# A change to a kernel

A Trainium2 kernel in Tile for eight cores. Each change is traced through the code before it is run; then its result is given, and at the end why.

## The inputs

From the reference program:

~~~python
kernel_name = 'mk_seq_preln_d1_jaxref_r4_3fe075'
~~~

The reference program's inputs, by name, type and shape, before any split over the cores:

~~~text
L0_attn_inputs: bfloat16 [16, 512, 256]
L0_attn_W_qkv: bfloat16 [256, 4096]
L0_attn_W_out: bfloat16 [2048, 256]
L0_ffn_U1: bfloat16 [256, 64]
L0_ffn_V1: bfloat16 [64, 1024]
L0_ffn_b1: bfloat16 [1024]
L0_ffn_U2: bfloat16 [1024, 64]
L0_ffn_V2: bfloat16 [64, 256]
L0_ffn_b2: bfloat16 [256]
~~~

## The kernel

This version passes the check below.

~~~python
import math
import numpy as np
import concourse.bass as bass
import concourse.tile as tile
from concourse import mybir
from concourse.libnrt import PhysicalAddress
from concourse.replica_groups import get_dma_mask_from_physical, logical_to_physical_core_id
FP = mybir.dt.float32
BF = mybir.dt.bfloat16
ACT = mybir.ActivationFunctionType
ALU = mybir.AluOpType
NB, S, D = 2, 512, 256
NH, NKV, HD = 32, 16, 64
NG = 8
EPS = 1e-5
def input_shard_spec():
    return {"L0_attn_inputs": (("core_a", "core_b", "hbm"), None, None)}
def _slopes():
    base = 2.0 ** (-(2.0 ** (-(math.log2(NH) - 3))))
    return (base ** np.arange(1, NH + 1, dtype=np.float32)).astype(np.float32)
def kernel(tc: tile.TileContext, ins: dict, outs: list) -> None:
    nc = tc.nc
    x_in = ins["L0_attn_inputs"]
    wqkv = ins["L0_attn_W_qkv"]
    wout = ins["L0_attn_W_out"]
    out = outs[0]
    slopes = _slopes()
    p = np.arange(128, dtype=np.float32)
    bias_np = np.zeros((128, NH * 4), np.float32)
    for h in range(NH):
        for d in range(4):
            bias_np[:, h * 4 + d] = slopes[h] * (p - 56.0 - 128.0 * d)
    bias_dr = nc.inline_tensor(bias_np, name="alibi_bias_tab")
    cst_dr = nc.inline_tensor(np.eye(128, dtype=np.float32), name="const_tab")
    from contextlib import ExitStack
    with ExitStack() as es:
        cpool = es.enter_context(tc.tile_pool(name="cpool", bufs=1))
        wpool = es.enter_context(tc.tile_pool(name="wpool", bufs=1))
        qkpool = es.enter_context(tc.tile_pool(name="qkpool", bufs=3))
        apool = es.enter_context(tc.tile_pool(name="apool", bufs=1))
        spool = es.enter_context(tc.tile_pool(name="spool", bufs=2))
        ppool = es.enter_context(tc.tile_pool(name="ppool", bufs=4))
        fpool = es.enter_context(tc.tile_pool(name="fpool", bufs=2))
        ps_sc = es.enter_context(tc.tile_pool(name="ps_sc", bufs=2, space=bass.MemoryType.PSUM))
        ps_r = es.enter_context(tc.tile_pool(name="ps_r", bufs=4, space=bass.MemoryType.PSUM))
        x_sb = cpool.tile([128, 8, D], BF, name="x_sb")
        for b in range(2):
            eng = (nc.sync, nc.scalar)[b]
            eng.dma_start(out=x_sb[:, b * 4 : b * 4 + 4, :], in_=x_in[b, :, :].rearrange("(t p) d -> p t d", p=128))
        ident = cpool.tile([128, 128], BF, name="ident")
        nc.gpsimd.dma_start(out=ident[:], in_=cst_dr[:, :])
        btab = cpool.tile([128, NH * 4], FP, name="btab")
        nc.gpsimd.dma_start(out=btab[:], in_=bias_dr[:, :])
        nhalf = cpool.tile([128, 8], FP, name="nhalf")
        nc.gpsimd.memset(nhalf[:], -0.5)
        wq = wpool.tile([128, 4, 2048], BF, name="wq", offset=0)
        wk = wpool.tile([128, 4, 1024], BF, name="wk", offset=16384)
        wv = wpool.tile([128, 4, 1024], BF, name="wv", offset=24576)
        def load_w(dst, n0, n1, c0, eng):
            for half in range(2):
                eng.dma_start(
                    out=dst[64 * half : 64 * half + 64, :, n0:n1],
                    in_=wqkv[:, c0 + n0 : c0 + n1].rearrange("(c p) n -> p c n", p=64),
                )
        load_w(wk, 0, 256, 2048, nc.scalar)
        load_w(wq, 0, 256, 0, nc.sync)
        load_w(wv, 0, 256, 3072, nc.scalar)
        load_w(wq, 256, 2048, 0, nc.sync)
        load_w(wk, 256, 1024, 2048, nc.sync)
        load_w(wv, 256, 1024, 3072, nc.sync)
        wo = cpool.tile([128, 24, D], BF, name="wo")
        for half in range(2):
            nc.sync.dma_start(
                out=wo[64 * half : 64 * half + 64, :, :], in_=wout[0 : 24 * HD, :].rearrange("(h p) n -> p h n", p=64)
            )
        wo2 = cpool.tile([128, 2, 2, D], BF, name="wo2")
        for gg in range(2):
            for s in range(2):
                r0 = (24 + 4 * gg + 2 * s) * HD
                nc.sync.dma_start(
                    out=wo2[64 * s : 64 * s + 64, gg, :, :], in_=wout[r0 : r0 + 2 * HD, :].rearrange("(r p) n -> p r n", p=64)
                )
        u1 = cpool.tile([128, 2, 64], BF, name="u1")
        nc.sync.dma_start(out=u1[:], in_=ins["L0_ffn_U1"][:, :].rearrange("(k p) r -> p k r", p=128))
        v1 = cpool.tile([65, 1024], BF, name="v1")
        nc.sync.dma_start(out=v1[0:64, :], in_=ins["L0_ffn_V1"][:, :])
        nc.sync.dma_start(out=v1[64:65, :], in_=ins["L0_ffn_b1"][:].rearrange("(o n) -> o n", o=1))
        u2 = cpool.tile([128, 8, 64], BF, name="u2")
        nc.sync.dma_start(out=u2[:], in_=ins["L0_ffn_U2"][:, :].rearrange("(f p) r -> p f r", p=128))
        v2 = cpool.tile([65, D], BF, name="v2")
        nc.sync.dma_start(out=v2[0:64, :], in_=ins["L0_ffn_V2"][:, :])
        nc.sync.dma_start(out=v2[64:65, :], in_=ins["L0_ffn_b2"][:].rearrange("(o n) -> o n", o=1))
        def ln_stats(src, ntile, tag):
            mv = spool.tile([128, ntile, 2], FP, name="mv_" + tag)
            for i in range(ntile):
                st = spool.tile([128, 6], FP, name="st_" + tag)
                nc.vector.bn_stats(out=st[:], in_=src(i))
                nc.vector.bn_aggr(out=mv[:, i, :], in_=st[:])
            rs = spool.tile([128, ntile], FP, name="rs_" + tag)
            ve = spool.tile([128, ntile], FP, name="ve_" + tag)
            nc.vector.tensor_scalar(out=ve[:], in0=mv[:, :, 1], scalar1=EPS, scalar2=None, op0=ALU.add)
            nc.gpsimd.tensor_tensor(out=rs[:], in0=ve[:], in1=nhalf[:, 0:ntile], op=ALU.pow)
            return mv, rs
        def ln_apply(src, ntile, dst, mv, rs):
            for i in range(ntile):
                nc.vector.tensor_scalar(
                    out=dst(i), in0=src(i), scalar1=mv[:, i, 0:1], scalar2=rs[:, i : i + 1],
                    op0=ALU.subtract, op1=ALU.mult,
                )
        def ln(src, ntile, dst, tag):
            ln_apply(src, ntile, dst, *ln_stats(src, ntile, tag))
        xn = cpool.tile([128, 8, D], BF, name="xn")
        xnT = cpool.tile([128, 4, S], BF, name="xnT")
        pt1 = [ps_r.tile([128, 2, S], BF, name="pt%d" % i, tag="rot") for i in range(2)]
        for b in range(2):
            ln(lambda i: x_sb[:, b * 4 + i, :], 4, lambda i: xn[:, b * 4 + i, :], "ln1")
            lo, hi = 64 * b, 64 * b + 64
            for t in range(4):
                for c in range(4):
                    nc.tensor.transpose(
                        out=pt1[c // 2][lo:hi, c % 2, t * 128 : (t + 1) * 128],
                        in_=xn[:, b * 4 + t, c * 64 : c * 64 + 64], identity=ident,
                    )
        nc.vector.tensor_copy(out=xnT[:, 0:2, :], in_=pt1[0][:])
        nc.scalar.copy(out=xnT[:, 2:4, :], in_=pt1[1][:])
        qk, vt, wg = {}, {}, {}
        def reorder(g, lo_eng, hi_eng):
            t = qkpool.tile([128, 4, 3, 2, 64], BF, name="wg", tag="wg", bufs=2)
            wg[g] = t
            kv = wk[64:128, :, g * 128 : (g + 1) * 128].rearrange("p c (s n) -> p c s n", n=64)
            for s in range(2):
                hi_eng(out=t[64:128, :, 2, s, :], in_=kv[:, :, 1 - s, :])
            for s in range(2):
                w = wq[:, :, g * 256 + s * 128 : g * 256 + s * 128 + 128].rearrange("p c (r n) -> p c r n", n=64)
                lo_eng(out=t[0:64, :, 0:2, s, :], in_=w[0:64])
                hi_eng(out=t[64:128, :, 0:2, 1 - s, :], in_=w[64:128])
        def proj_qk(g, r):
            if g not in qk:
                qk[g] = qkpool.tile([128, 3, 2, S], BF, name="qk", tag="qk")
            pb = [ps_r.tile([128, S], FP, name="pqk%d" % i, tag="rot") for i in range(2)]
            def step(c0, c1):
                for c in range(c0, c1):
                    for hf in range(2):
                        lo, hi = 64 * hf, 64 * hf + 64
                        if r == 2 and hf == 0:
                            w = wk[lo:hi, c, g * 128 : (g + 1) * 128]
                        else:
                            w = wg[g][lo:hi, c, r, :, :].rearrange("p s n -> p (s n)")
                        nc.tensor.matmul(pb[hf][:], lhsT=w, rhs=xnT[lo:hi, c, :], start=(c == 0), stop=(c == 3))
            step(0, 2)
            yield
            step(2, 4)
            for hf in range(2):
                eng = nc.scalar.copy if g == 0 and hf == 1 and r != 1 else nc.vector.tensor_copy
                eng(out=qk[g][:, r, hf, :], in_=pb[hf][:])
            yield
        def proj_v(g):
            vt[g] = qkpool.tile([128, 2, 4, 2, 65], BF, name="vt", tag="vt", bufs=4)
            nc.gpsimd.memset(vt[g][:, :, :, :, 64:65], 1.0)
            pb = [ps_r.tile([128, 4, 128], FP, name="pv%d" % i, tag="rot") for i in range(2)]
            def step(t0, t1):
                for t in range(t0, t1):
                    for c in range(4):
                        for hf in range(2):
                            lo, hi = 64 * hf, 64 * hf + 64
                            nc.tensor.matmul(
                                pb[hf][:, t, :], lhsT=xnT[lo:hi, c, t * 128 : (t + 1) * 128],
                                rhs=wv[lo:hi, c, g * 128 : (g + 1) * 128], start=(c == 0), stop=(c == 3),
                            )
            step(0, 2)
            yield
            step(2, 4)
            for hf in range(2):
                nc.vector.tensor_copy(
                    out=vt[g][:, hf, :, :, 0:64], in_=pb[hf][:].rearrange("p t (a n) -> p t a n", n=64)
                )
            yield
        def proj(g):
            yield from proj_qk(g, 2)
            yield from proj_qk(g, 0)
            yield from proj_qk(g, 1)
            yield from proj_v(g)
        def layout(i0, i1):
            spans, idx, o = {}, {}, 0
            for d in range(4):
                js = [j for j in range(4) if i0 <= j + d < i1]
                spans[d] = (o, js)
                for j in js:
                    idx[(j, j + d)] = o
                    o += 1
            return spans, idx
        PIECES = {"full": (0, 4, ((0,), (1,), (2, 3))), "lo": (0, 2, ((0, 1),)), "hi": (2, 4, ((0, 2), (1, 3)))}
        def scores(pt, spec, piece):
            i0, i1, tiles = PIECES[piece]
            spans, _ = layout(i0, i1)
            same = spec[0][3] == spec[1][3]
            for dl in tiles:
                sc = ps_sc.tile([128, 2, S], FP, name="sc", tag="sc")
                off = 0
                parts = []
                for d in dl:
                    o, js = spans[d]
                    for k, j in enumerate(js):
                        for hf in range(2):
                            lo, hi = 64 * hf, 64 * hf + 64
                            g, r, sl, h = spec[hf]
                            nc.tensor.matmul(
                                sc[:, hf, off + k * 128 : off + (k + 1) * 128],
                                lhsT=qk[g][lo:hi, 2, sl, j * 128 : (j + 1) * 128],
                                rhs=qk[g][lo:hi, r, sl, (j + d) * 128 : (j + d + 1) * 128],
                                start=True, stop=True,
                            )
                    parts.append((d, off, o, len(js)))
                    off += len(js) * 128
                for d, po, o, n in parts:
                    for hs in ((slice(0, 2),) if same else (slice(0, 1), slice(1, 2))):
                        h = spec[hs.start][3]
                        nc.scalar.activation(
                            out=pt[:, hs, o : o + n, :],
                            in_=sc[:, hs, po : po + n * 128].rearrange("p s (j q) -> p s j q", q=128),
                            func=ACT.Exp, bias=btab[:, h * 4 + d : h * 4 + d + 1], scale=0.125,
                        )
                    if d == 0:
                        nc.gpsimd.affine_select(
                            out=pt[:, :, o : o + n, :], in_=pt[:, :, o : o + n, :], pattern=[[0, 2], [0, n], [1, 128]],
                            compare_op=ALU.is_ge, fill=0.0, base=0, channel_multiplier=-1,
                        )
                yield
        rl = cpool.tile([128, NH, 2, 4], FP, name="rl")
        def av(pt, s, g, hh, b, odst, piece):
            a = hh // 2
            h = 4 * g + hh
            i0, i1, _ = PIECES[piece]
            ni = i1 - i0
            _, idx = layout(i0, i1)
            u = ps_r.tile([128, ni, 65], FP, name="u", tag="rot")
            for i in range(i0, i1):
                for j in range(i + 1):
                    nc.tensor.matmul(
                        u[:, i - i0, :], lhsT=pt[:, s, idx[(j, i)], :], rhs=vt[g][:, b, j, a, :],
                        start=(j == 0), stop=(j == i),
                    )
            nc.vector.reciprocal(out=rl[:, h, b, i0:i1], in_=u[:, :, 64])
            nc.vector.tensor_tensor(
                out=odst, in0=u[:, :, 0:64], in1=rl[:, h, b, i0:i1].unsqueeze(2).broadcast_to([128, ni, 64]), op=ALU.mult
            )
        att = apool.tile([128, 24, S], BF, name="att")
        att2 = apool.tile([128, 2, 4, S], BF, name="att2")
        yacc = cpool.tile([128, 8, D], FP, name="yacc")
        def outproj_main(tp, k):
            i0 = [b * 4 + 2 * tp for b in range(2)]
            pb = [ps_r.tile([128, 2, D], FP, name="po%d" % i, tag="rot") for i in range(2)]
            for kk, h0, h1 in ((0, 0, 8), (0, 8, 16), (0, 16, 24), (1, 0, 8), (1, 8, 16), (1, 16, 24)):
                t = 2 * tp + kk
                for h in range(h0, h1):
                    for b in range(2):
                        lo, hi = 64 * b, 64 * b + 64
                        nc.tensor.matmul(
                            pb[b][:, kk, :], lhsT=att[lo:hi, h, t * 128 : (t + 1) * 128], rhs=wo[lo:hi, h, :],
                            start=(h == 0), stop=(h == 23),
                        )
                if (kk, h0) != (1, 16):
                    yield
            for b in range(2):
                nc.vector.tensor_tensor(
                    out=yacc[:, i0[b] : i0[b] + 2, :], in0=pb[b][:], in1=x_sb[:, i0[b] : i0[b] + 2, :], op=ALU.add
                )
            yield
        def run(gen, n=1):
            for _ in range(n):
                if next(gen, "end") == "end":
                    return
        def chain(gens):
            for x in gens:
                yield from x
        reorder(0, nc.gpsimd.tensor_copy, nc.scalar.copy)
        run(proj_qk(0, 2), 100)
        run(proj_qk(0, 0), 100)
        reorder(1, nc.gpsimd.tensor_copy, nc.gpsimd.tensor_copy)
        fills = chain([proj_qk(0, 1), proj_v(0)] + [proj(g) for g in range(1, NG)])
        nfill = 4 + 8 * (NG - 1)
        done = 0
        pts = {}
        osb = {}
        def av_main(n):
            g, hh = n // 4, n % 4
            if hh == 0:
                osb[g] = spool.tile([128, 4, 4, 2, 64], BF, name="osb", tag="osb")
            for b in range(2):
                av(pts[n], b ^ (hh // 2), g, hh, b, osb[g][:, hh, :, b, :], "full")
            last = g == 5
            if hh == 3 and not last or hh == 1 and last:
                nh = hh + 1
                nc.sync.dma_start_transpose(
                    out=att[:, 4 * g : 4 * g + nh, :].rearrange("p h (i q) -> p (h i) q", q=128),
                    in_=osb[g][:, 0:nh].rearrange("p h i b d -> p (h i b d)"),
                )
            elif hh >= 2 and last:
                pt = ps_r.tile([128, S], BF, name="ptm", tag="rot")
                for i in range(4):
                    nc.tensor.transpose(
                        out=pt[:, i * 128 : (i + 1) * 128], in_=osb[g][:, hh, i, :, :].rearrange("p b d -> p (b d)"), identity=ident
                    )
                nc.vector.tensor_copy(out=att[:, n, :], in_=pt[:])
        for n in range(24):
            g, hh = n // 4, n % 4
            if hh == 0 and g + 2 < NG:
                reorder(g + 2, nc.gpsimd.tensor_copy, nc.gpsimd.tensor_copy)
            a, r = hh // 2, hh % 2
            pts[n] = ppool.tile([128, 2, 10, 128], BF, name="P", tag="P")
            sc = scores(pts[n], [(g, r, a ^ hf, n) for hf in range(2)], "full")
            for k in range(2):
                run(sc)
                want = -(-(2 * n + k + 1) * nfill // 48)
                run(fills, want - done)
                done = want
            run(sc, 2)
            if n > 0:
                av_main(n - 1)
        TOK = {0: (0, 0, 4), 1: (1, 0, 2), 2: (1, 2, 4)}
        NAME = {0: "full", 1: "lo", 2: "hi"}
        def scores_tail(pc, q):
            b = TOK[pc][0]
            gg, r = q // 2, q % 2
            pts[(pc, q)] = ppool.tile([128, 2, 10, 128], BF, name="P", tag="P")
            return scores(
                pts[(pc, q)], [(6 + gg, r, b, 24 + 4 * gg + 2 * (hf ^ b) + r) for hf in range(2)], NAME[pc]
            )
        def av_tail(pc, q):
            b, i0, i1 = TOK[pc]
            ni = i1 - i0
            gg, r = q // 2, q % 2
            o2 = spool.tile([128, ni, 2, 64], BF, name="o2", tag="o2_%d" % ni, bufs=3)
            for s in range(2):
                av(pts[(pc, q)], s ^ b, 6 + gg, 2 * s + r, b, o2[:, :, s, :], NAME[pc])
            dst = att2[:, b, q, i0 * 128 : i1 * 128]
            if q < 3:
                nc.sync.dma_start_transpose(
                    out=dst.rearrange("p (i q) -> p i q", q=128), in_=o2[:].rearrange("p i s d -> p (i s d)")
                )
            else:
                pt = ps_r.tile([128, ni * 128], BF, name="pto", tag="rot")
                for i in range(ni):
                    nc.tensor.transpose(
                        out=pt[:, i * 128 : (i + 1) * 128], in_=o2[:, i, :, :].rearrange("p s d -> p (s d)"), identity=ident
                    )
                nc.vector.tensor_copy(out=dst, in_=pt[:])
        ysb = [fpool.tile([128, TOK[pc][2] - TOK[pc][1], D], BF, name="ysb%d" % pc, bufs=1) for pc in range(3)]
        pTs = {}
        def tail_a(pc):
            b, t0, t1 = TOK[pc]
            nt = t1 - t0
            xn2 = fpool.tile([128, nt, D], BF, name="xn2", tag="xn2_%d" % nt)
            stats = []
            for tp in range(nt // 2):
                po = ps_r.tile([128, 2, D], FP, name="po", tag="rot")
                i0 = b * 4 + t0 + 2 * tp
                for kk in range(2):
                    t = t0 + 2 * tp + kk
                    for q in range(4):
                        nc.tensor.matmul(
                            po[:, kk, :], lhsT=att2[:, b, q, t * 128 : (t + 1) * 128], rhs=wo2[:, q // 2, q % 2, :],
                            start=(q == 0), stop=(q == 3),
                        )
                for kk in range(2):
                    nc.vector.tensor_tensor(
                        out=yacc[:, i0 + kk, :], in0=po[:, kk, :], in1=yacc[:, i0 + kk, :], op=ALU.add
                    )
                stats.append(ln_stats(lambda i: yacc[:, i0 + i, :], 2, "ln2"))
                yield
            for tp in range(nt // 2):
                i0 = b * 4 + t0 + 2 * tp
                ln_apply(lambda i: yacc[:, i0 + i, :], 2, lambda i: xn2[:, 2 * tp + i, :], *stats[tp])
            yield
            xT = fpool.tile([128, 2, nt * 128], BF, name="xT", tag="xT%d" % nt)
            pt = ps_r.tile([128, 2, nt, 128], BF, name="pt2", tag="rot")
            for i in range(nt):
                for k in range(2):
                    nc.tensor.transpose(out=pt[:, k, i, :], in_=xn2[:, i, k * 128 : (k + 1) * 128], identity=ident)
            nc.vector.tensor_copy(out=xT[:], in_=pt[:].rearrange("p k i q -> p k (i q)"))
            yield
            pp = ps_r.tile([64, nt * 128], FP, name="pp", tag="rot")
            for k in range(2):
                nc.tensor.matmul(pp[:], lhsT=u1[:, k, :], rhs=xT[:, k, :], start=(k == 0), stop=(k == 1))
            nc.vector.tensor_copy(out=pTs[pc][0:64, :], in_=pp[:])
            yield
        for pc in range(3):
            nt = TOK[pc][2] - TOK[pc][1]
            pTs[pc] = fpool.tile([65, nt * 128], BF, name="pT%d" % pc, bufs=1)
            nc.gpsimd.memset(pTs[pc][64:65, :], 1.0)
        qTs = {}
        for pc in range(3):
            nt = TOK[pc][2] - TOK[pc][1]
            qTs[pc] = fpool.tile([65, nt * 128], BF, name="qT%d" % pc, bufs=1)
            nc.gpsimd.memset(qTs[pc][64:65, :], 1.0)
        def tail_b(pc):
            b, t0, t1 = TOK[pc]
            n = (t1 - t0) * 128
            nf = 1024 // n
            hT = fpool.tile([128, 8, n], BF, name="hT", tag="hT%d" % n, bufs=512 // n)
            qp = None
            for fp in range(8 // nf + 1):
                if fp < 8 // nf:
                    hp = ps_sc.tile([128, nf, n], FP, name="hp", tag="sc")
                    for q in range(nf):
                        f = nf * fp + q
                        nc.tensor.matmul(
                            hp[:, q, :], lhsT=v1[:, f * 128 : (f + 1) * 128], rhs=pTs[pc][:], start=True, stop=True
                        )
                    nc.scalar.activation(out=hT[:, nf * fp : nf * fp + nf, :], in_=hp[:], func=ACT.Gelu_apprx_tanh)
                    yield
                if fp > 0:
                    if qp is None:
                        qp = ps_r.tile([64, n], FP, name="qp", tag="rot")
                    for f in range(nf * (fp - 1), nf * fp):
                        nc.tensor.matmul(qp[:], lhsT=u2[:, f, :], rhs=hT[:, f, :], start=(f == 0), stop=(f == 7))
                    if fp == 8 // nf:
                        nc.vector.tensor_copy(out=qTs[pc][0:64, :], in_=qp[:])
                    yield
            for tp in range((t1 - t0) // 2):
                yp = ps_r.tile([128, 2, D], FP, name="yp", tag="rot")
                for k in range(2):
                    i = 2 * tp + k
                    nc.tensor.matmul(yp[:, k, :], lhsT=qTs[pc][:, i * 128 : (i + 1) * 128], rhs=v2[:], start=True, stop=True)
                i0 = b * 4 + t0 + 2 * tp
                nc.vector.tensor_tensor(
                    out=ysb[pc][:, 2 * tp : 2 * tp + 2, :], in0=yp[:], in1=yacc[:, i0 : i0 + 2, :], op=ALU.add
                )
            yield
        om = chain(outproj_main(tp, 0) for tp in range(2))
        a0, a1, a2 = (tail_a(pc) for pc in range(3))
        b0, b1, b2 = (tail_b(pc) for pc in range(3))
        plan = {
            (0, 0): ((om,), (om,), ()), (0, 1): ((), (om,), ()), (0, 2): ((om,), (om,), ()), (0, 3): ((om,), (om,), (om,)),
            (1, 0): ((om,), ()), (1, 1): ((om,), ()), (1, 2): ((om,), (a0,)), (1, 3): ((om,), (a0,)),
            (2, 0): ((), (a0,), (a0,)), (2, 1): ((a0, a1), (b0,), (b0, b0, b0)), (2, 2): ((a1,), (b0, b0, b0, a1), (b0, b0)),
            (2, 3): ((), (a1, b0), (b0,)),
        }
        prev = None
        for pc in range(3):
            for q in range(4):
                sc = scores_tail(pc, q)
                groups = plan[(pc, q)]
                for grp in groups[:-1]:
                    run(sc)
                    for x in grp:
                        run(x)
                run(sc, 4)
                if prev is None:
                    av_main(23)
                else:
                    av_tail(*prev)
                for x in groups[-1]:
                    run(x)
                prev = (pc, q)
        av_tail(2, 3)
        for x in (b1, a2, b1, b1, a2, b1, a2, b1, a2, b2, b2, b2, b2, b2):
            run(x)
        for x in (om, a0, a1, a2, b0, b1, b2):
            run(x, 100)
        land = [
            wpool.tile([128, 8, TOK[pc][2] - TOK[pc][1], D], BF, name="land%d" % pc, offset=o * 16384 // 2)
            for pc, o in ((0, 0), (1, 2), (2, 3))
        ]
        with tc.collective(replica_groups=[list(range(8))], shared_outs=[x[:] for x in land], sems=3) as cc:
            for arm in tc.SwitchCoreId([mybir.EngineType.Pool, mybir.EngineType.SP], n=128):
                rank = arm.logical % 8
                root_phys = logical_to_physical_core_id(arm.logical - rank, arm.node_id_4)
                if rank == 0:
                    total = 0
                    cc.wait_entry_barrier(synchronizes=[x[:] for x in land])
                    for r in range(1, 8):
                        sp = logical_to_physical_core_id(arm.logical + r, arm.node_id_4)
                        total += bin(get_dma_mask_from_physical(sp, root_phys)).count("1")
                    for pc in range(3):
                        b, t0, t1 = TOK[pc]
                        def dst(r):
                            return out[2 * r + b, t0 * 128 : t1 * 128, :].rearrange("(t p) d -> p t d", p=128)
                        nc.sync.dma_start(out=dst(0), in_=ysb[pc][:])
                        cc.wait_inc(cc.sems[pc], total, acquire=[land[pc][:]])
                        for r in range(1, 8):
                            nc.sync.dma_start(out=dst(r), in_=land[pc][:, r])
                else:
                    pa = PhysicalAddress.from_phys(root_phys, node_id=arm.node_id_4)
                    for pc in range(3):
                        cc.remote_dma(
                            land[pc][:, rank].rearrange("p t d -> p (t d)"), ysb[pc][:].rearrange("p t d -> p (t d)"),
                            remote_sem=cc.sems[pc], pid=pa.pnc, routing_id=pa.rid,
                            dma_engine_mask=get_dma_mask_from_physical(arm.pa.phys, root_phys),
                        )
~~~

## The check

Each version is built for the chip and then run in the instruction-level simulator with its race detector on. The run must end, and the outputs must be finite and agree with the reference within bounds. A version can fail by a data race, a semaphore race, a deadlock, NaN or inf, wrong values, a read of memory that it has not written, or a refusal by the build. The simulator fills memory that was never written with NaN and refuses most reads of bytes that still belong to an earlier tile. Tile gives a tile its slot at its first write; tiles of one tag take their slots in the order in which the code first writes them, while other ready work may be reordered; a deadlock over slots is found when the kernel is built. The race detector takes semaphore waits and drains, with what follows from them, as order. Queue order serves between TensorE's matmuls and transposes, except in the row-tile case below; on another engine it does not order a compute instruction's write after an earlier compute instruction's read, whatever the distance. It also counts as data races, when nothing orders them, two engines on one PSUM bank and 32-partition quadrant, reads included; two matmuls from different row tiles of one tiling mode into one bank and quadrant; and two Pool instructions in which different Q7 cores both read or both write the same 16 partitions, the cores being counted from each operand's start partition. A wait on an engine's compute instruction covers its earlier compute instructions. Most reads of SBUF or PSUM bytes last written under another tensor's name are refused, padding included.

## Change 1, to the kernel above

~~~diff
--- before.py
+++ after.py
@@ -101,14 +101,14 @@
             nc.vector.tensor_scalar(out=ve[:], in0=mv[:, :, 1], scalar1=EPS, scalar2=None, op0=ALU.add)
             nc.gpsimd.tensor_tensor(out=rs[:], in0=ve[:], in1=nhalf[:, 0:ntile], op=ALU.pow)
             return mv, rs
-        def ln_apply(src, ntile, dst, mv, rs):
+        def ln_apply(src, ntile, dst, mv, rs, eng):
             for i in range(ntile):
-                nc.vector.tensor_scalar(
+                eng.tensor_scalar(
                     out=dst(i), in0=src(i), scalar1=mv[:, i, 0:1], scalar2=rs[:, i : i + 1],
                     op0=ALU.subtract, op1=ALU.mult,
                 )
         def ln(src, ntile, dst, tag):
-            ln_apply(src, ntile, dst, *ln_stats(src, ntile, tag))
+            ln_apply(src, ntile, dst, *ln_stats(src, ntile, tag), nc.vector)
         xn = cpool.tile([128, 8, D], BF, name="xn")
         xnT = cpool.tile([128, 4, S], BF, name="xnT")
         pt1 = [ps_r.tile([128, 2, S], BF, name="pt%d" % i, tag="rot") for i in range(2)]
@@ -370,7 +370,7 @@
                 yield
             for tp in range(nt // 2):
                 i0 = b * 4 + t0 + 2 * tp
-                ln_apply(lambda i: yacc[:, i0 + i, :], 2, lambda i: xn2[:, 2 * tp + i, :], *stats[tp])
+                ln_apply(lambda i: yacc[:, i0 + i, :], 2, lambda i: xn2[:, 2 * tp + i, :], *stats[tp], nc.gpsimd)
             yield
             xT = fpool.tile([128, 2, nt * 128], BF, name="xT", tag="xT%d" % nt)
             pt = ps_r.tile([128, 2, nt, 128], BF, name="pt2", tag="rot")
@@ -432,10 +432,12 @@
         b0, b1, b2 = (tail_b(pc) for pc in range(3))
         plan = {
             (0, 0): ((om,), (om,), ()), (0, 1): ((), (om,), ()), (0, 2): ((om,), (om,), ()), (0, 3): ((om,), (om,), (om,)),
-            (1, 0): ((om,), ()), (1, 1): ((om,), ()), (1, 2): ((om,), (a0,)), (1, 3): ((om,), (a0,)),
-            (2, 0): ((), (a0,), (a0,)), (2, 1): ((a0, a1), (b0,), (b0, b0, b0)), (2, 2): ((a1,), (b0, b0, b0, a1), (b0, b0)),
-            (2, 3): ((), (a1, b0), (b0,)),
+            (1, 0): ((om,), ()), (1, 1): ((om,), ()), (1, 2): ((om,), (a0, a0)), (1, 3): ((om,), (a0, a0)),
+            (2, 0): ((a0,), (a0,), (a0,)), (2, 1): ((a1,), (a1,), (a1,)), (2, 2): ((), (b0,) * 7, (b0, a1)),
+            (2, 3): ((), (b0,), ()),
         }
+        plan[(1, 2)] = ((om,), (a0,))
+        plan[(1, 3)] = ((om,), (a0,))
         prev = None
         for pc in range(3):
             for q in range(4):
@@ -453,22 +455,38 @@
                 for x in groups[-1]:
                     run(x)
                 prev = (pc, q)
-        av_tail(2, 3)
-        for x in (b1, a2, b1, b1, a2, b1, a2, b1, a2, b2, b2, b2, b2, b2):
-            run(x)
-        for x in (om, a0, a1, a2, b0, b1, b2):
+        run(b0, 100)
+        for x in (om, a0):
             run(x, 100)
         land = [
             wpool.tile([128, 8, TOK[pc][2] - TOK[pc][1], D], BF, name="land%d" % pc, offset=o * 16384 // 2)
             for pc, o in ((0, 0), (1, 2), (2, 3))
         ]
         with tc.collective(replica_groups=[list(range(8))], shared_outs=[x[:] for x in land], sems=3) as cc:
+            def send(arm, rank, root_phys, pc):
+                pa = PhysicalAddress.from_phys(root_phys, node_id=arm.node_id_4)
+                cc.remote_dma(
+                    land[pc][:, rank].rearrange("p t d -> p (t d)"), ysb[pc][:].rearrange("p t d -> p (t d)"),
+                    remote_sem=cc.sems[pc], pid=pa.pnc, routing_id=pa.rid,
+                    dma_engine_mask=get_dma_mask_from_physical(arm.pa.phys, root_phys),
+                )
+            for arm in tc.SwitchCoreId([mybir.EngineType.Pool], n=128):
+                rank = arm.logical % 8
+                root_phys = logical_to_physical_core_id(arm.logical - rank, arm.node_id_4)
+                if rank == 0:
+                    cc.wait_entry_barrier(synchronizes=[])
+                else:
+                    send(arm, rank, root_phys, 0)
+            av_tail(2, 3)
+            for x in (a2, b1, b1, b1, b1, a2, b1, a2, a2, b2, b2, b2, b2, b2):
+                run(x)
+            for x in (a1, a2, b1, b2):
+                run(x, 100)
             for arm in tc.SwitchCoreId([mybir.EngineType.Pool, mybir.EngineType.SP], n=128):
                 rank = arm.logical % 8
                 root_phys = logical_to_physical_core_id(arm.logical - rank, arm.node_id_4)
                 if rank == 0:
                     total = 0
-                    cc.wait_entry_barrier(synchronizes=[x[:] for x in land])
                     for r in range(1, 8):
                         sp = logical_to_physical_core_id(arm.logical + r, arm.node_id_4)
                         total += bin(get_dma_mask_from_physical(sp, root_phys)).count("1")
@@ -481,10 +499,5 @@
                         for r in range(1, 8):
                             nc.sync.dma_start(out=dst(r), in_=land[pc][:, r])
                 else:
-                    pa = PhysicalAddress.from_phys(root_phys, node_id=arm.node_id_4)
-                    for pc in range(3):
-                        cc.remote_dma(
-                            land[pc][:, rank].rearrange("p t d -> p (t d)"), ysb[pc][:].rearrange("p t d -> p (t d)"),
-                            remote_sem=cc.sems[pc], pid=pa.pnc, routing_id=pa.rid,
-                            dma_engine_mask=get_dma_mask_from_physical(arm.pa.phys, root_phys),
-                        )
+                    for pc in range(1, 3):
+                        send(arm, rank, root_phys, pc)
~~~

### Trace

1. The hunks in order.
 - `ln_apply` gains `eng`. `ln` passes `nc.vector`; `tail_a` passes `nc.gpsimd`. This touches `yacc`, `mv`, `rs` and `xn2`, all SBUF.
 - `plan` is rewritten from (1,2) on; two entries are then overwritten with their old values. It moves steps of `a0`, `a1` and `b0`, with tags "rot", "sc", `xn2_*`, `mv_ln2` and `rs_ln2`.
 - After the loop, `run(b0, 100)` and the drains of `om` and `a0` come first; `av_tail(2, 3)` moves away.
 - Inside the collective: a helper `send`; a first switch over Pool only, in which the root runs `wait_entry_barrier(synchronizes=[])` and the others send piece 0; then the rest of the tail.
 - The second switch (Pool, SP) loses the entry barrier and sends pieces 1 and 2 only.

2. Operands of the Pool `tensor_scalar`. `in0=yacc[:, i0+i, :]` is fp32 [128,256] in SBUF, the scalars `mv[:, i, 0:1]` and `rs[:, i:i+1]` are both fp32 [128,1] in SBUF, and the output is bf16 in `xn2`. The Trainium skill's PSUM page bars GpSimd from PSUM; no operand lies there, since `po` is consumed by VectorE's add into `yacc`. Subtract then mult is plain arithmetic. All operands start at partition 0, so core k serves the same 16 partitions in each.

3. Does Pool now read `rs` straight after its own `pow` with stale data? Both instructions span partitions 0 to 127, so no different core is involved. The dependency is also one that Tile tracks. `nhalf`, memset on Pool and read by Pool's `pow`, has the same form.

4. Can the Pool write of a later `rs` overtake a Pool read of an earlier one? `rs_ln2` has 2 slots and 4 tiles: a0 makes #1 and #2, a1 #3, a2 #4. #3 reuses #1, so `pow` writes bytes that `ln_apply` read on Pool, and queue order alone is not order for the detector. But `mv_ln2` rotates alike: `bn_aggr` on VectorE for mv #3 must wait for the release of mv #1, whose last readers are the same Pool `tensor_scalar` instructions. `ve` follows on VectorE and `pow` waits for `ve`. The chain Pool read, Vector write, `ve`, Pool `pow` orders the reuse. The same holds for #4 after #2.

5. Slot order of the statistics. If a1's statistics came before a0's apply, with two slots they would have to wait for it. a0's five steps fall at (1,2), (1,3) and three in (2,0); apply is step 3, in (2,0). a1's step 1 is in (2,1) and its apply, step 2, is also in (2,1). a2 begins after the loop. No cycle.

6. Step counts and data readiness.
 - `om` yields 6 per `tp`, 12 in all. The plan gives 2+1+2+3 in piece 0, then 1+1+1+1. At (1,2) step 11 has run; a0's step 1 needs `yacc` 0 to 1, written at step 6. At (1,3) step 12 precedes a0's step 2, which needs `yacc` 2 to 3.
 - a0 reads `att2[:, 0, q]` for q 0 to 3; q=3 is written by `av_tail(0,3)` in iteration (1,0). It closes.
 - a1 reads `att2[:, 1, q, 0:256]`; q=3 is written by `av_tail(1,3)` in (2,0). a1's steps are (2,1) three times and (2,2) once: 4, which is 1+1+1+1.
 - a1's `yacc` rows 4 and 5 are written at om step 6.
 - b0 has n=512, nf=2: 1 + 3×2 + 1 + 1 = 9 steps. The plan gives 7+1 in (2,2) and 1 in (2,3). `pTs[0]` is finished in (2,0). `run(b0, 100)` therefore adds nothing.

7. PSUM slots. "sc" is 2 tiles of 4 KiB, 4 banks; "rot" is 4 banks; total 8. b0's `qp` is opened at step 3 and closed at step 8, so it holds one "rot" slot across `av_tail(2,1)` in (2,2). That call needs two `u` tiles one after the other, each freed by the reciprocal and the multiply. In the same window a1's `pp` comes after step 8. Demand stays below 4 and each holder is freed by work earlier in code order. `hp` and `sc` share the tag "sc"; each is freed by its own ScalarE activations. `(b0,) * 7` is issued after the second yield of the "hi" generator, so no score tile is left half filled.

8. Tail inside the collective. The order is av_tail(2,3), a2, b1×4, a2, b1, a2, a2, b2×5. b1 with n=256 has 1+2+1+1 = 5 steps, so its fifth is the `ysb[1]` write. a2 has 4 steps, all before b2. b2's 5 steps write `ysb[2]`. `av_tail(2,3)` takes the q=3 branch, so a TensorE transpose and a Vector copy write `att2` before a2 reads it. `pts[(2,3)]` was filled in the loop. The later drains find nothing.

9. `send(arm, rank, root_phys, 0)` reads `ysb[0]`. Its writer is b0's ninth step in (2,3), before the collective in code order, and nothing writes `ysb[0]` again. The root's `dma_start(out=dst(0), in_=ysb[0][:])` only reads it.

10. Landing bytes. `land0` is 16384 bytes at offset 0 over `wq`; `land1` 8192 at 16384 over `wk`; `land2` 8192 at 24576 over `wv`. Could the earlier arrival hit weights still in use? The last readers are `reorder(7)` and proj of group 7, which ended inside the main loop over 24 heads; no tail step reads `wq`, `wk` or `wv`. The tail uses `qk`, `vt`, `wo2`, `u1`, `v1`, `u2`, `v2`. `shared_outs` still names all three tiles at entry, so their readiness is tied there.

11. `synchronizes=[]`. Does the root read `land` before data arrives? The reads stay behind `cc.wait_inc(cc.sems[pc], total, acquire=[land[pc][:]])`, with `total` summed over the seven senders' masks. Each sender increments `sems[0]` once per engine in the first switch and `sems[1]`, `sems[2]` in the second, so every semaphore reaches the same count as before. Piece 0 is not sent twice: the second loop is `range(1, 3)`. What an empty list changes in the builder is not printed; the remaining printed order for the reads is the acquire.

12. Waiting cycle. In the first switch the root's Pool has the explicit wait for entry and the senders' Pool the send of piece 0. Neither depends on tail work of another core: entry comes before the tail, and the root's `wait_inc` comes after it. Pool's later work in the tail, `pow` and `ln_apply` for a2, sits behind the first switch and is only delayed. No cycle appears.

13. Crossbar transposes near remote writes. `av_tail(2,2)` issues a DMA transpose in (2,3), shortly before the send. The skill's hang page asks for a cycle of remote writes in flight; the printed data writes all go to the root, and Tile serializes transposes against sends. No closing edge is visible.

14. Weighing. Operands, steps, slots, counts and landing lifetimes all close. The riskiest new access is the early remote write into `land[0]`, with the barrier naming no tensors; it is held by `shared_outs` at entry and by the `wait_inc` acquire before the read. The residual doubt is the unprinted meaning of the empty list and of ordinary work between two switches; were it to fail, a race on `land` or a build refusal would come first. The forecast is a pass.

Verdict before the run: it passes the check (chance of passing: 64 in 100).

### Result

The version passed the check.

## Why change 1 passed

A near version read memory that it had not written, or went out of bounds:

~~~text
concourse.bass_interp.WorkerFailure: Worker process crashed during simulation: 1 (exit code 1), 2 (exit code 1), 3 (exit code 1), 4 (exit code 1), 5 (exit code 1), 6 (exit code 1), 7 (exit code 1), 8 (exit code 1)
Worker 1 raised RuntimeError: Attempt to read data for sbuf tensor pT0_2218 (id: 96) accessed memory that's partially uninitialized
(The other workers' errors are in this exception's `raised`, and on stderr.)
~~~

From that version to this one:

~~~diff
--- before.py
+++ after.py
@@ -434,6 +434,6 @@
             (0, 0): ((om,), (om,), ()), (0, 1): ((), (om,), ()), (0, 2): ((om,), (om,), ()), (0, 3): ((om,), (om,), (om,)),
             (1, 0): ((om,), ()), (1, 1): ((om,), ()), (1, 2): ((om,), (a0, a0)), (1, 3): ((om,), (a0, a0)),
-            (2, 0): ((a0,), (a0,), ()), (2, 1): ((a1,), (a1,), (a1,)), (2, 2): ((), (b0, b0, b0, b0), (b0, b0, a1)),
-            (2, 3): ((), (b0, b0), (b0,)),
+            (2, 0): ((a0,), (a0,), (a0,)), (2, 1): ((a1,), (a1,), (a1,)), (2, 2): ((), (b0,) * 7, (b0, a1)),
+            (2, 3): ((), (b0,), ()),
         }
         plan[(1, 2)] = ((om,), (a0,))
~~~

The easiest place to break is the split of `tail_a` for piece 0 against the first step of `b0`. `tail_a(0)` yields five times: two output projections, one apply, one step of transposes, and one of the two `pp` matmuls with `nc.vector.tensor_copy(out=pTs[pc][0:64, :], in_=pp[:])`. `tail_b(0)` reads all of it at once through `rhs=pTs[pc][:]`.

The two overwrites `plan[(1, 2)] = ((om,), (a0,))` and `plan[(1, 3)] = ((om,), (a0,))` leave one `a0` in each of those iterations. The other three steps come from `(2, 0): ((a0,), (a0,), (a0,))`. Then rows 0 to 63 of `pTs[0]` are written before the first `b0` in (2,2). Row 64 has its memset earlier.

The near version had `(2, 0): ((a0,), (a0,), ())`: four steps in all, with the fifth left to the drain after the loop. Its `b0` in (2,2) read `pTs[0]` with only row 64 written, and the message names that tile: `pT0_2218`, partially uninitialized. The rule comes from the code and the message: Tile follows dependencies in traced order, so a reader traced before its writer gets no data.

The early send holds too: `ysb[0]` is written by the ninth `b0` in (2,3), ahead of `send`.

The trace in hindsight. Steps 5 and 6 decided it: step 5 counts five `a0` steps, three in (2,0), and step 6 says "`pTs[0]` is finished in (2,0)".



The result settles the doubt in steps 11 and 14: `synchronizes=[]` and tail work between two switches built and ran clean in the simulator. Step 11 had left the builder's part open. The hang that step 13 weighs is one of the chip, and a pass in the simulator does not settle it.

To carry over. When generator steps are moved in a hand-written schedule, count the yields of the producer up to the last write that a consumer's step reads and check that all of them are issued before that step, after any later overwrite of the schedule's entries.
